# Projection and early-expert fill work interleaved with attention, and the hand-over of PSUM banks from attention to the expert phase

A Trainium2 kernel in raw Bass for eight cores, reviewed for correctness before it was run.

## The reference

~~~python
import numpy as np
import jax
import jax.numpy as jnp
def _softmax(x, axis=-1):
    return jax.nn.softmax(x, axis=axis)
def _gelu(x):
    return jax.nn.gelu(x, approximate=True)
def _silu(x):
    return jax.nn.silu(x)
def _sigmoid(x):
    return jax.nn.sigmoid(x)
def _layernorm(x, axis=-1, eps=1e-5):
    m = jnp.mean(x, axis=axis, keepdims=True)
    v = jnp.var(x, axis=axis, keepdims=True)
    return (x - m) / jnp.sqrt(v + eps)
def _scatter_add(tgt, idx, src, axis=0):
    return tgt.at[idx].add(src)
def _segment_sum(src, seg, n):
    return jax.ops.segment_sum(src, seg, n)
kernel_name = 'mk_seq_postln_d1_jaxref_1024_1cb6d5'
def setup_inputs(seed: int = 0):
    np.random.seed(seed)
    _w = jnp.asarray
    def _L0_attn_setup():
        import jax, jax.numpy as jnp
        import numpy as np
        NUM_HEADS = 16
        key = jax.random.key(seed)
        kx, kq, kk, kv = jax.random.split(key, 4)
        N, S, D = (2, 4096, 1024)
        scale = 1.0 / np.sqrt(D)
        x = jax.random.normal(kx, (N, S, D), dtype=jnp.float32)
        Wq = jax.random.normal(kq, (D, D), dtype=jnp.float32) * scale
        Wk = jax.random.normal(kk, (D, D), dtype=jnp.float32) * scale
        Wv = jax.random.normal(kv, (D, D), dtype=jnp.float32) * scale
        return {'x': x, 'Wq': Wq, 'Wk': Wk, 'Wv': Wv}
    _L0_attn_in = _L0_attn_setup()
    def _L0_ffn_setup():
        import jax, jax.numpy as jnp
        import numpy as np
        HIDDEN = 1024
        NUM_EXPERTS = 16
        TOP_K = 6
        EPS = 1e-10
        key = jax.random.key(seed)
        k1, k2, k3, k4 = jax.random.split(key, 4)
        tokens = jax.random.normal(k1, (4, 2048, HIDDEN), dtype=jnp.float32)
        bound = 1.0 / np.sqrt(HIDDEN)
        router_w = jax.random.uniform(k2, (NUM_EXPERTS, HIDDEN), jnp.float32, -bound, bound)
        router_b = jax.random.uniform(k3, (NUM_EXPERTS,), jnp.float32, -bound, bound)
        expert_w = jax.random.normal(k4, (NUM_EXPERTS, HIDDEN, HIDDEN), dtype=jnp.float32) / np.sqrt(HIDDEN)
        return {'tokens': tokens, 'router_w': router_w, 'router_b': router_b, 'expert_w': expert_w}
    _L0_ffn_in = _L0_ffn_setup()
    _d = {
        "L0_attn_x": _L0_attn_in["x"],
        "L0_attn_Wq": _L0_attn_in["Wq"],
        "L0_attn_Wk": _L0_attn_in["Wk"],
        "L0_attn_Wv": _L0_attn_in["Wv"],
        "L0_ffn_router_w": _L0_ffn_in["router_w"],
        "L0_ffn_router_b": _L0_ffn_in["router_b"],
        "L0_ffn_expert_w": _L0_ffn_in["expert_w"],
    }
    _x0 = _d["L0_attn_x"]
    _d["L0_attn_x"] = jax.random.normal(jax.random.fold_in(jax.random.key(seed), 1), (4, 4096, 1024), dtype=_x0.dtype)
    del _x0
    return _d
def reference(L0_attn_x, L0_attn_Wq, L0_attn_Wk, L0_attn_Wv, L0_ffn_router_w, L0_ffn_router_b, L0_ffn_expert_w):
    def _L0_attn_ref(x, Wq, Wk, Wv):
        import jax, jax.numpy as jnp
        import numpy as np
        NUM_HEADS = 16
        N, S, D = x.shape
        H = NUM_HEADS
        hd = D // H
        q = (x @ Wq.T).reshape(N, S, H, hd).transpose(0, 2, 1, 3)
        k = (x @ Wk.T).reshape(N, S, H, hd).transpose(0, 2, 1, 3)
        v = (x @ Wv.T).reshape(N, S, H, hd).transpose(0, 2, 1, 3)
        energy = jnp.einsum('nhqd,nhkd->nhqk', q, k)
        attn = jax.nn.softmax(energy / jnp.sqrt(jnp.float32(hd)), axis=3)
        out = jnp.einsum('nhql,nhld->nhqd', attn, v)
        return out.transpose(0, 2, 1, 3).reshape(N, S, D)
    def _L0_ffn_ref(tokens, router_w, router_b, expert_w):
        import jax, jax.numpy as jnp
        import numpy as np
        HIDDEN = 1024
        NUM_EXPERTS = 16
        TOP_K = 6
        EPS = 1e-10
        B, S, H = tokens.shape
        E = expert_w.shape[0]
        T = B * S
        logits = jnp.einsum('bsh,eh->bse', tokens, router_w) + router_b
        probs = jax.nn.softmax(logits, axis=-1)
        top_p, top_i = jax.lax.top_k(probs, TOP_K)
        top_p = top_p / (jnp.sum(top_p, axis=-1, keepdims=True) + EPS)
        x = tokens.reshape(T, H)
        flat_i = top_i.reshape(T, TOP_K)
        flat_p = top_p.reshape(T, TOP_K)
        gate = jnp.zeros((T, E), dtype=flat_p.dtype)
        gate = gate.at[jnp.arange(T)[:, None], flat_i].add(flat_p)
        acc = jnp.maximum(jnp.sum(gate, axis=-1), EPS)
        out = jnp.zeros_like(x)
        for e in range(E):
            out = out + x @ expert_w[e] * gate[:, e:e + 1]
        out = (out / acc[:, None]).reshape(B, S, H)
        out = out + EPS * jnp.sum(top_p, axis=-1, keepdims=True)
        return out
    x = L0_attn_x
    x = _layernorm(x + _L0_attn_ref(x, L0_attn_Wq, L0_attn_Wk, L0_attn_Wv), axis=-1)
    x = _layernorm(x + _L0_ffn_ref(x, L0_ffn_router_w, L0_ffn_router_b, L0_ffn_expert_w), axis=-1)
    return x
~~~

## The kernel before

This version failed with a data race:

~~~text
PsumBankConflict: PSUM bank conflict (core 0): PE WRITE(s_PS) and the earlier DVE READ(s_PS) both use PSUM bank 7, partitions 0-31, and nothing orders them: the earlier instruction is DVE instruction #377 and engine PE is only synchronized with DVE instructions through #376. Two engines may not access one 2048-byte PSUM bank within the same 32-partition quadrant at the same time, reads included and whether or not their bytes overlap (here partitions 0-127 on DVE and 0-127 on PE): the bank is one single-ported RAM per partition and the hardware does not arbitrate. On trn2 the NEFF runs to completion and NRT reports TRAINIUM_NC_ERROR_TYPE_PSUM_COLLISION (NRT_EXEC_COMPLETED_WITH_ERR, code 1004), a colliding read can return corrupted data and a colliding Activation or DVE write is mostly dropped; measured for every pairing of a PE write, an Activation read or write and a DVE read or write in one block, clean across quadrants and across banks. Order the two with a semaphore wait, or put them on different banks. (neuron-cc's scheduler fences such pairs, in a pass concourse does not run; Tile serializes the accesses to each PSUM bank.)
[cut]
~~~

~~~python
import numpy as np
import ml_dtypes
import concourse.bass as bass
import concourse.mybir as mybir
from concourse.bass_utils import run_bass_kernel_spmd
dt = mybir.dt
AF = mybir.ActivationFunctionType
ALU = mybir.AluOpType
AX = mybir.AxisListType
BF16 = ml_dtypes.bfloat16
D = 1024
SQ = 4096
TOK = 2048
NE = 16
CH = 8
NPAIR = 8
NSEC = SQ // 512
NKC = SQ // 128
NQB = TOK // 512
NT = TOK // 128
NWIN = NQB * NKC
EPS_LN = 1e-5
EPS_MOE = 1e-10
VW = 66
RING = 4
MM512 = 216.0
class Line:
    def __init__(self, sem):
        self.sem = sem
        self.n = 0
        self.fns = []
        self.passed = {}
    def do(self, fn):
        self.fns.append(fn)
    def tick(self, fn):
        self.n += 1
        self.fns.append(lambda e: fn(e).then_inc(self.sem, 1))
        return (self.sem, self.n)
    def wait(self, token):
        if token is None:
            return
        sem, v = token
        if self.passed.get(id(sem), 0) >= v:
            return
        self.passed[id(sem)] = v
        self.fns.append(lambda e: e.wait_ge(sem, v))
def build():
    nc = bass.Bass("TRN2", target_bir_lowering=False)
    d_xs = nc.dram_tensor("xs", [NSEC, 128, 4096], dt.float32, kind="ExternalInput").ap()
    d_xtm = nc.dram_tensor("xtm", [TOK, D], dt.float32, kind="ExternalInput").ap()
    d_wp = nc.dram_tensor("wp", [NPAIR, 128, 3072], dt.float32, kind="ExternalInput").ap()
    d_rw = nc.dram_tensor("rw", [128, CH * NE], dt.float32, kind="ExternalInput").ap()
    d_rb = nc.dram_tensor("rb", [128, 4 * NE], dt.float32, kind="ExternalInput").ap()
    d_ew = nc.dram_tensor("ew", [NE, 128, CH * D], dt.float32, kind="ExternalInput").ap()
    d_idb = nc.dram_tensor("idb", [128, 128], dt.bfloat16, kind="ExternalInput").ap()
    d_y = nc.dram_tensor("y", [TOK, D], dt.float32, kind="ExternalOutput").ap()
    cms = []
    def alloc(name, shape, dtype, psum=False):
        cm = nc.psum_tensor(name, shape, dtype) if psum else nc.sbuf_tensor(name, shape, dtype)
        cms.append(cm)
        return cm.__enter__()
    def mksem(name):
        cm = nc.semaphore(name)
        cms.append(cm)
        return cm.__enter__()
    idb = alloc("s_idb", [128, 128], dt.bfloat16)
    rwb = alloc("s_rwb", [128, CH * NE], dt.bfloat16)
    rb4 = alloc("s_rb4", [128, 4 * NE], dt.float32)
    XT = alloc("s_XT", [128, NSEC * 4096], dt.bfloat16)
    ACC = alloc("s_ACC", [128, NT * D], dt.float32)
    KV = alloc("s_KV", [128, 2 * (SQ + NKC * 2 * VW + TOK)], dt.bfloat16)
    WP = alloc("s_WP", [128, 2 * 3072], dt.bfloat16)
    PR = alloc("s_PR", [128, RING * 1024], dt.bfloat16)
    X1B = alloc("s_X1B", [128, 2 * D], dt.bfloat16)
    TMP = alloc("s_TMP", [128, 512], dt.float32)
    RZ = alloc("s_RZ", [128, 8], dt.float32)
    GT = alloc("s_GT", [128, NT * NE], dt.float32)
    EP2 = alloc("s_EP2", [128, NT], dt.float32)
    ST = alloc("s_ST", [128, 12], dt.float32)
    MV = alloc("s_MV", [128, NT * 2], dt.float32)
    LV = alloc("s_LV", [128, NT], dt.float32)
    RS = alloc("s_RS", [128, NT], dt.float32)
    LG = alloc("s_LG", [128, 64], dt.float32)
    EX = alloc("s_EX", [128, 64], dt.float32)
    SL = alloc("s_SL", [128, 64], dt.float32)
    M8 = alloc("s_M8", [128, 32], dt.float32)
    SM = alloc("s_SM", [128, 40], dt.float32)
    PS = alloc("s_PS", [128, 4096], dt.float32, psum=True)
    def bank(i, w=512):
        return PS[:, i * 512: i * 512 + w]
    def kt_buf(c):
        return KV[:, (c % 2) * SQ: (c % 2 + 1) * SQ]
    VOFF = 2 * SQ
    VSZ = NKC * 2 * VW
    def v_buf(c):
        return KV[:, VOFF + (c % 2) * VSZ: VOFF + (c % 2 + 1) * VSZ]
    QOFF = VOFF + 2 * VSZ
    def q_buf(c):
        return KV[:, QOFF + (c % 2) * TOK: QOFF + (c % 2 + 1) * TOK]
    def w_buf(c, m):
        o = (c % 2) * 3072 + m * 1024
        return WP[:, o: o + 1024]
    def xsec(s):
        return XT[:, s * 4096: (s + 1) * 4096]
    def acc(t, lo=0, hi=D):
        return ACC[:, t * D + lo: t * D + hi]
    X1T = XT[:, 0:NT * D]
    EWB = [XT[:, 16384:24576], XT[:, 24576:32768], KV[:, 0:8192], KV[:, 8192:16384]]
    gC = mksem("gC")
    gX = [mksem(f"gX{s}") for s in range(NSEC)]
    gW = [mksem("gW0"), mksem("gW1")]
    gE = [mksem(f"gE{i}") for i in range(4)]
    yA = mksem("yA")
    yO = mksem("yO")
    T = Line(mksem("tS"))
    V = Line(mksem("vS"))
    S = Line(mksem("sS"))
    G = Line(mksem("pS"))
    Y = Line(mksem("yS"))
    def load(line, dst, src, sem):
        line.do(lambda e: e.dma_start(out=dst, in_=src).then_inc(sem, 16))
    def vdrain():
        V.do(lambda v: v.drain())
    w_tok = {}
    x_tok = {}
    def load_w(c, gate=None):
        G.wait(gate)
        load(G, WP[:, (c % 2) * 3072: (c % 2 + 1) * 3072], d_wp[c], gW[c % 2])
        w_tok[c] = (gW[c % 2], 16 * (c // 2 + 1))
    load_w(0)
    for s in range(NSEC):
        load(G, xsec(s), d_xs[s], gX[s])
        x_tok[s] = (gX[s], 16)
        if s == 1:
            load_w(1)
        if s == 0:
            load(G, rwb[:, :], d_rw, gC)
            load(G, idb[:, :], d_idb, gC)
            load(G, rb4[:, :], d_rb, gC)
    const_tok = (gC, 48)
    for t in range(NT):
        load(Y, acc(t), d_xtm[t * 128:(t + 1) * 128, :], yA)
    x0_tok = (yA, 16 * NT)
    V.do(lambda v: v.memset(KV[:, VOFF:VOFF + 2 * VSZ], 1.0))
    vdrain()
    fu = [0]
    evac = {}
    unfinished = [False]
    k_tok, q_tok, v_tok = {}, {}, {}
    def fill_bank():
        u = fu[0]
        fu[0] += 1
        return u, 6 + u % 2
    def unit_kq(c, s, m):
        u, b = fill_bank()
        T.wait(evac.get(u - 2))
        T.wait(w_tok[c])
        T.wait(x_tok[s])
        for dc in range(CH):
            def mm(t, dc=dc):
                return t.matmul(bank(b), w_buf(c, m)[:, dc * 128:(dc + 1) * 128],
                                xsec(s)[:, dc * 512:(dc + 1) * 512],
                                start=(dc == 0), stop=(dc == CH - 1))
            unfinished[0] = dc < CH - 1
            if dc < CH - 1:
                T.do(mm)
            else:
                done = T.tick(mm)
            yield MM512
        V.wait(done)
        dst = (kt_buf(c) if m == 0 else q_buf(c))[:, s * 512:(s + 1) * 512]
        tok = V.tick(lambda v: v.tensor_copy(dst, bank(b)))
        evac[u] = tok
        (k_tok if m == 0 else q_tok)[(c, s)] = tok
    def unit_v(c, s):
        u, b = fill_bank()
        T.wait(evac.get(u - 2))
        T.wait(w_tok[c])
        T.wait(x_tok[s])
        for tt in range(4):
            for dc in range(CH):
                def mm(t, dc=dc, tt=tt):
                    return t.matmul(
                        PS[:, b * 512 + tt * 128: b * 512 + (tt + 1) * 128],
                        xsec(s)[:, dc * 512 + tt * 128: dc * 512 + (tt + 1) * 128],
                        w_buf(c, 2)[:, dc * 128:(dc + 1) * 128],
                        start=(dc == 0), stop=(dc == CH - 1))
                if (tt, dc) != (3, CH - 1):
                    T.do(mm)
                else:
                    done = T.tick(mm)
                if dc % 4 == 3:
                    yield MM512
        V.wait(done)
        dst = v_buf(c).rearrange("p (k h w) -> p k h w", h=2, w=VW)[:, s * 4:(s + 1) * 4, :, 0:64]
        src = bank(b).rearrange("p (k h w) -> p k h w", h=2, w=64)
        tok = V.tick(lambda v: v.tensor_copy(dst, src))
        evac[u] = tok
        v_tok[(c, s)] = tok
    def run(unit):
        for _ in unit:
            pass
    act = {}
    epi = {}
    pending = []
    credit = [0.0]
    def fill(ns):
        credit[0] = min(credit[0] + ns, 4 * MM512)
        while pending and credit[0] >= MM512 / 2:
            cost = next(pending[0], None)
            if cost is None:
                pending.pop(0)
            else:
                credit[0] -= cost
    def settle():
        while unfinished[0]:
            next(pending[0])
    def need(table, key):
        while key not in table:
            if next(pending[0], None) is None:
                pending.pop(0)
        return table[key]
    def split(n):
        c, w = divmod(n, NWIN)
        qb, kc = divmod(w, NKC)
        return c, qb, kc
    def scores(n):
        c, qb, kc = split(n)
        T.wait(act.get(n - 2))
        T.wait(need(k_tok, (c, kc // 4)))
        T.wait(need(q_tok, (c, qb)))
        for h in range(2):
            def mm(t, h=h):
                rows = slice(h * 64, (h + 1) * 64)
                return t.matmul(bank((n % 2) * 2 + h),
                                kt_buf(c)[rows, kc * 128:(kc + 1) * 128],
                                q_buf(c)[rows, qb * 512:(qb + 1) * 512],
                                start=True, stop=True, tile_position=(h * 64, 0))
            if h == 0:
                T.do(mm)
            else:
                done = T.tick(mm)
        S.wait(done)
        act[n] = S.tick(lambda s: s.activation(
            PR[:, (n % RING) * 1024:(n % RING + 1) * 1024],
            PS[:, (n % 2) * 1024:(n % 2 + 1) * 1024],
            AF.Exp, bias=-3.0, scale=0.125))
    def values(n):
        c, qb, kc = split(n)
        T.wait(act[n])
        T.wait(need(v_tok, (c, kc // 4)))
        if kc == 0:
            T.wait(epi.get((c * NQB + qb) - 1))
        done = None
        for h in range(2):
            for q in range(4):
                def mm(t, h=h, q=q):
                    return t.matmul(
                        PS[:, 2048 + h * 512 + q * VW: 2048 + h * 512 + q * VW + 65],
                        PR[:, (n % RING) * 1024 + h * 512 + q * 128:
                           (n % RING) * 1024 + h * 512 + (q + 1) * 128],
                        v_buf(c)[:, (kc * 2 + h) * VW: (kc * 2 + h) * VW + 65],
                        start=(kc == 0 and q == 0), stop=(kc == NKC - 1),
                        skip_group_check=True)
                if kc == NKC - 1 and h == 1 and q == 3:
                    done = T.tick(mm)
                else:
                    T.do(mm)
        if done is not None:
            epilogue(c, qb, done)
    def epilogue(c, qb, done):
        V.wait(done)
        V.wait(x0_tok)
        o = PS[:, 2048:3072].rearrange("p (h w) -> p h w", h=2)[:, :, 0:4 * VW].rearrange(
            "p h (q w) -> p h q w", w=VW)
        rz = RZ[:, :].rearrange("p (h q) -> p h q", h=2)
        V.do(lambda v: v.reciprocal(rz, o[:, :, :, 64]))
        vdrain()
        tmp = TMP[:, :].rearrange("p (h q w) -> p h q w", h=2, w=64)
        for h in range(2):
            def mul(v, h=h):
                return v.tensor_tensor(tmp[:, h], o[:, h, :, 0:64],
                                       rz[:, h].unsqueeze(2).to_broadcast([128, 4, 64]),
                                       ALU.mult)
            if h == 0:
                V.do(mul)
            else:
                epi[c * NQB + qb] = V.tick(mul)
        vdrain()
        for h in range(2):
            lo = (2 * c + h) * 64
            a = ACC[:, qb * 4 * D:(qb + 1) * 4 * D].rearrange(
                "p (q w) -> p q w", q=4)[:, :, lo:lo + 64]
            V.do(lambda v, a=a, h=h: v.tensor_tensor(a, tmp[:, h], a, ALU.add))
    x1_tok, x1t_tok, gate_tok, mv_tok, rs_tok = {}, {}, {}, {}, {}
    def mv(t, k):
        return MV[:, t * 2 + k: t * 2 + k + 1]
    def stats(t):
        vdrain()
        for k in range(2):
            V.do(lambda v, k=k: v.bn_stats(ST[:, k * 6:(k + 1) * 6], acc(t, k * 512, (k + 1) * 512)))
        vdrain()
        mv_tok[t] = V.tick(lambda v: v.bn_aggr(MV[:, t * 2: t * 2 + 2], ST[:, :]))
    def rstd(t):
        S.wait(mv_tok[t])
        S.do(lambda s: s.activation(LV[:, t:t + 1], mv(t, 1), AF.Ln, bias=eps_ap[:, :], scale=1.0))
        S.do(lambda s: s.drain())
        rs_tok[t] = S.tick(lambda s: s.activation(RS[:, t:t + 1], LV[:, t:t + 1], AF.Exp,
                                                  bias=0.0, scale=-0.5))
    eps_ap = alloc("s_eps", [128, 1], dt.float32)
    V.do(lambda v: v.memset(eps_ap[:, :], EPS_LN))
    def x1b(t):
        return X1B[:, (t % 2) * D:(t % 2 + 1) * D]
    def normal1(t):
        V.wait(rs_tok[t])
        V.wait(x1t_tok.get(t - 2))
        V.do(lambda v: v.tensor_scalar(x1b(t), acc(t), mv(t, 0), RS[:, t:t + 1],
                                       ALU.subtract, ALU.mult))
        x1_tok[t] = V.tick(lambda v: v.tensor_scalar(acc(t), acc(t), mv(t, 0), RS[:, t:t + 1],
                                                     ALU.subtract, ALU.mult))
    def turn1(t):
        T.wait(x1_tok[t])
        T.wait(const_tok)
        for half in range(2):
            u, b = fill_bank()
            T.wait(evac.get(u - 2))
            for cc in range(4):
                def mm(t_, cc=cc, half=half, b=b):
                    d0 = (half * 4 + cc) * 128
                    return t_.matmul(PS[:, b * 512 + cc * 128: b * 512 + (cc + 1) * 128],
                                     x1b(t)[:, d0:d0 + 128], idb[:, :], start=True, stop=True)
                if cc < 3:
                    T.do(mm)
                else:
                    done = T.tick(mm)
            V.wait(done)
            dst = X1T[:, t * D + half * 512: t * D + (half + 1) * 512]
            evac[u] = V.tick(lambda v, dst=dst, b=b: v.tensor_copy(dst, bank(b)))
        x1t_tok[t] = evac[u]
    lg_tok = {}
    def logits(qb):
        u, b = fill_bank()
        T.wait(evac.get(u - 2))
        T.wait(x1t_tok[qb * 4 + 3])
        for i in range(4):
            t = qb * 4 + i
            for dc in range(CH):
                def mm(t_, t=t, i=i, dc=dc):
                    return t_.matmul(PS[:, b * 512 + i * NE: b * 512 + (i + 1) * NE],
                                     X1T[:, t * D + dc * 128: t * D + (dc + 1) * 128],
                                     rwb[:, dc * NE:(dc + 1) * NE],
                                     start=(dc == 0), stop=(dc == CH - 1))
                if (i, dc) != (3, CH - 1):
                    T.do(mm)
                else:
                    done = T.tick(mm)
        V.wait(done)
        V.wait(const_tok)
        evac[u] = V.tick(lambda v: v.tensor_tensor(LG[:, :], bank(b, 64), rb4[:, :], ALU.add))
        l3 = LG[:, :].rearrange("p (i e) -> p i e", i=4)
        vdrain()
        V.do(lambda v: v.reduce_max(SM[:, 0:4], l3, axis=AX.X))
        vdrain()
        lg_tok[qb] = V.tick(lambda v: v.tensor_tensor(
            l3, l3, SM[:, 0:4].unsqueeze(2).to_broadcast([128, 4, NE]), ALU.subtract))
    ex_tok = {}
    def router_exp(qb):
        S.wait(lg_tok[qb])
        ex_tok[qb] = S.tick(lambda s: s.activation(EX[:, :], LG[:, :], AF.Exp, bias=0.0, scale=1.0))
    def gating(qb):
        V.wait(ex_tok[qb])
        e3 = EX[:, :].rearrange("p (i e) -> p i e", i=4)
        s3 = SL[:, :].rearrange("p (i e) -> p i e", i=4)
        m3 = M8[:, :].rearrange("p (i k) -> p i k", i=4)
        def sm(k):
            return SM[:, k * 4:(k + 1) * 4]
        def wide(ap):
            return ap.unsqueeze(2).to_broadcast([128, 4, NE])
        V.do(lambda v: v.reduce_sum(sm(1), e3, axis=AX.X))
        for i in range(4):
            V.do(lambda v, i=i: v.max(M8[:, i * 8:(i + 1) * 8], EX[:, i * NE:(i + 1) * NE]))
        vdrain()
        V.do(lambda v: v.reciprocal(sm(2), sm(1)))
        V.do(lambda v: v.reduce_sum(sm(3), m3[:, :, 0:6], axis=AX.X))
        V.do(lambda v: v.tensor_tensor(s3, e3, m3[:, :, 5:6].to_broadcast([128, 4, NE]), ALU.is_ge))
        vdrain()
        V.do(lambda v: v.tensor_tensor(sm(4), sm(3), sm(2), ALU.mult))
        vdrain()
        V.do(lambda v: v.tensor_scalar(sm(5), sm(4), EPS_MOE, None, ALU.add))
        vdrain()
        V.do(lambda v: v.reciprocal(sm(6), sm(5)))
        vdrain()
        V.do(lambda v: v.tensor_tensor(sm(7), sm(4), sm(6), ALU.mult))
        V.do(lambda v: v.tensor_tensor(sm(8), sm(2), sm(6), ALU.mult))
        vdrain()
        V.do(lambda v: v.tensor_scalar(EP2[:, qb * 4:(qb + 1) * 4], sm(7), EPS_MOE, None, ALU.mult))
        V.do(lambda v: v.tensor_scalar(sm(9), sm(7), EPS_MOE, None, ALU.max))
        vdrain()
        V.do(lambda v: v.reciprocal(sm(1), sm(9)))
        vdrain()
        V.do(lambda v: v.tensor_tensor(sm(3), sm(8), sm(1), ALU.mult))
        vdrain()
        V.do(lambda v: v.tensor_tensor(e3, e3, wide(sm(3)), ALU.mult))
        vdrain()
        g3 = GT[:, qb * 64:(qb + 1) * 64].rearrange("p (i e) -> p i e", i=4)
        gate_tok[qb] = V.tick(lambda v: v.tensor_tensor(g3, s3, e3, ALU.mult))
        vdrain()
    e_tok = {}
    mm_end = {}
    stt = {}
    eps_tok = {}
    early = set()
    def load_e(e, gate=None):
        G.wait(gate)
        load(G, EWB[e % 4], d_ew[e], gE[e % 4])
        e_tok[e] = (gE[e % 4], 16 * (e // 4 + 1))
    def gcol(e, t):
        return GT[:, t * NE + e: t * NE + e + 1]
    def expert_early(e, t):
        T.wait(e_tok[e])
        T.wait(x1t_tok[t])
        early.add((e, t))
        for jh in range(2):
            u, b = fill_bank()
            T.wait(evac.get(u - 2))
            for dc in range(CH):
                def mm(t_, dc=dc, jh=jh, b=b):
                    return t_.matmul(bank(b), X1T[:, t * D + dc * 128: t * D + (dc + 1) * 128],
                                     EWB[e % 4][:, dc * D + jh * 512: dc * D + (jh + 1) * 512],
                                     start=(dc == 0), stop=(dc == CH - 1))
                unfinished[0] = dc < CH - 1
                if dc < CH - 1:
                    T.do(mm)
                else:
                    done = T.tick(mm)
                yield MM512
            V.wait(done)
            V.wait(eps_tok.get(t))
            a = acc(t, jh * 512, (jh + 1) * 512)
            evac[u] = V.tick(lambda v, a=a, b=b: v.scalar_tensor_tensor(
                a, bank(b), gcol(e, t), a, ALU.mult, ALU.add))
        if e == 0:
            add_eps(t, evac[u])
    def add_eps(t, after):
        S.wait(after)
        eps_tok[t] = S.tick(lambda s: s.activation(acc(t), acc(t), AF.Identity,
                                                   bias=EP2[:, t:t + 1], scale=1.0))
    slots = [0]
    slot_free = {}
    def expert(e, t):
        i = slots[0]
        slots[0] += 1
        o = (i % 4) * 1024
        T.wait(slot_free.get(i - 4))
        T.wait(e_tok[e])
        T.wait(x1t_tok[t])
        for jh in range(2):
            for dc in range(CH):
                def mm(t_, dc=dc, jh=jh):
                    return t_.matmul(PS[:, o + jh * 512: o + (jh + 1) * 512],
                                     X1T[:, t * D + dc * 128: t * D + (dc + 1) * 128],
                                     EWB[e % 4][:, dc * D + jh * 512: dc * D + (jh + 1) * 512],
                                     start=(dc == 0), stop=(dc == CH - 1))
                if (jh, dc) != (1, CH - 1):
                    T.do(mm)
                else:
                    done = T.tick(mm)
        mm_end[e] = done
        V.wait(done)
        V.wait(gate_tok[t // 4])
        V.wait(eps_tok.get(t))
        slot_free[i] = V.tick(lambda v: v.scalar_tensor_tensor(
            acc(t), PS[:, o:o + 1024], gcol(e, t), acc(t), ALU.mult, ALU.add))
        if e == 0:
            add_eps(t, slot_free[i])
    def normal2(t):
        V.wait(rs_tok[t])
        o_tok = V.tick(lambda v: v.tensor_scalar(acc(t), acc(t), mv(t, 0), RS[:, t:t + 1],
                                                 ALU.subtract, ALU.mult))
        Y.wait(o_tok)
        load(Y, d_y[t * 128:(t + 1) * 128, :], acc(t), yO)
    later = {}
    def at(n, fn):
        later.setdefault(n, []).append(fn)
    last0 = (NPAIR - 1) * NWIN
    for qb in range(3):
        base = last0 + (qb + 1) * NKC + 5
        for i in range(4):
            t = qb * 4 + i
            at(base + 4 * i, lambda t=t: stats(t))
            at(base + 4 * i + 2, lambda t=t: rstd(t))
            at(base + 4 * i + 3, lambda t=t: normal1(t))
            at(base + 4 * i + 6, lambda t=t: turn1(t))
        at(base + 21, lambda qb=qb: logits(qb))
        at(base + 23, lambda qb=qb: router_exp(qb))
        at(base + 25, lambda qb=qb: gating(qb))
        at(base + 28, lambda qb=qb: pending.extend(
            expert_early(0, t) for t in range(qb * 4, qb * 4 + 4)))
    total = NPAIR * NWIN
    todo = []
    for n in range(total + 3):
        c, qb, kc = split(min(n, total - 1))
        w = n % NWIN
        if c == 0 and qb == 0 and kc % 4 == 0 and n < total:
            s = kc // 4
            run(unit_kq(0, s, 0))
            run(unit_v(0, s))
            if s == 0:
                run(unit_kq(0, 0, 1))
            elif s < NQB:
                run(unit_kq(0, s, 1))
        if n < total:
            if c == 0 and w == 32 or 0 < c < NPAIR - 1 and w == 4:
                for s in range(NSEC):
                    pending.append(unit_kq(c + 1, s, 0))
                    pending.append(unit_v(c + 1, s))
                    if s < NQB:
                        pending.append(unit_kq(c + 1, s, 1))
            scores(n)
            todo.append(n)
        doubles = 0
        if n >= total:
            while todo:
                values(todo.pop(0))
        else:
            while todo and todo[0] <= n - 2 and not (todo[0] % NKC == 0 and todo[0] > n - 3):
                values(todo.pop(0))
                doubles += 1
        if doubles < 2 and n < total:
            if c < NPAIR - 1:
                fill(360.0 if c == 0 else 290.0)
            else:
                fill(300.0)
        for fn in later.pop(n, []):
            settle()
            fn()
        if w == NWIN - 1 and c + 2 < NPAIR and n < total:
            run_all = list(pending)
            for unit in run_all:
                run(unit)
            pending.clear()
            load_w(c + 2, (T.sem, T.n))
        if n == last0 - 1:
            for unit in pending:
                run(unit)
            pending.clear()
            load_e(0, (T.sem, T.n))
            load_e(1)
    att_end = (T.sem, T.n)
    V.wait(att_end)
    load_e(2, att_end)
    load_e(3)
    rest = list(pending)
    pending.clear()
    for unit in rest:
        run(unit)
    T.wait(act[total - 1])
    T.wait((V.sem, V.n))
    head = [t for t in range(12) if (0, t) not in early]
    t0 = 12
    for t in range(t0, t0 + 4):
        stats(t)
        rstd(t)
        if head:
            expert(0, head.pop(0))
        normal1(t)
        if head:
            expert(0, head.pop(0))
    T.wait((V.sem, V.n))
    for t in range(t0, t0 + 4):
        turn1(t)
    logits(3)
    router_exp(3)
    gating(3)
    T.wait((V.sem, V.n))
    for t in head + list(range(12, 16)):
        expert(0, t)
    for e in range(1, NE):
        for t in range(NT):
            if (e, t) in early:
                continue
            expert(e, t)
            if e == NE - 1:
                stats(t)
                rstd(t)
                if t > 0:
                    normal2(t - 1)
        if e == 1:
            load_e(4, mm_end[0])
        if e + 3 < NE and e >= 2:
            load_e(e + 3, mm_end[e - 1])
    normal2(NT - 1)
    Y.wait((yO, 16 * NT))
    G.wait((yO, 16 * NT))
    with nc.Block() as block:
        @block.sync
        def _(e):
            for fn in Y.fns:
                fn(e)
        @block.gpsimd
        def _(e):
            for fn in G.fns:
                fn(e)
        @block.tensor
        def _(e):
            for fn in T.fns:
                fn(e)
        @block.vector
        def _(e):
            for fn in V.fns:
                fn(e)
        @block.scalar
        def _(e):
            for fn in S.fns:
                fn(e)
    for cm in cms[::-1]:
        cm.__exit__(None, None, None)
    return nc
_NC = None
def kernel(L0_attn_x, L0_attn_Wq, L0_attn_Wk, L0_attn_Wv,
           L0_ffn_router_w, L0_ffn_router_b, L0_ffn_expert_w):
    global _NC
    x = np.ascontiguousarray(np.asarray(L0_attn_x, dtype=np.float32))
    def by_pair(w):
        wt = np.asarray(w, np.float32).T.reshape(CH, 128, NPAIR, 128)
        return wt.transpose(2, 1, 0, 3)
    wp = np.ascontiguousarray(np.stack(
        [by_pair(L0_attn_Wk), by_pair(L0_attn_Wq), by_pair(L0_attn_Wv)], axis=2
    ).reshape(NPAIR, 128, 3072))
    rw = np.ascontiguousarray(np.asarray(L0_ffn_router_w, np.float32).T.reshape(
        CH, 128, NE).transpose(1, 0, 2).reshape(128, CH * NE))
    rb = np.ascontiguousarray(np.broadcast_to(
        np.tile(np.asarray(L0_ffn_router_b, np.float32), 4), (128, 4 * NE)))
    ew = np.ascontiguousarray(np.asarray(L0_ffn_expert_w, np.float32).reshape(
        NE, CH, 128, D).transpose(0, 2, 1, 3).reshape(NE, 128, CH * D))
    idb = np.eye(128, dtype=BF16)
    in_maps = []
    for core in range(8):
        n, h = core // 2, core % 2
        own = x[n, h * TOK:(h + 1) * TOK]
        other = x[n, (1 - h) * TOK:(2 - h) * TOK]
        xa = np.concatenate([own, other], axis=0).reshape(NSEC, 512, CH, 128)
        in_maps.append({
            "xs": np.ascontiguousarray(xa.transpose(0, 3, 2, 1).reshape(NSEC, 128, 4096)),
            "xtm": np.ascontiguousarray(own),
            "wp": wp, "rw": rw, "rb": rb, "ew": ew, "idb": idb,
        })
    if _NC is None:
        _NC = build()
    res = run_bass_kernel_spmd(_NC, in_maps, core_ids=list(range(8)))
    out = np.concatenate([r["y"] for r in res.results], axis=0)
    return out.reshape(4, SQ, D)
~~~

## The change

Fill units now emit their PSUM evacuation together with their last matmul, before giving control back. Whatever takes the next fill bank therefore finds the evacuation token it must wait for. In the tail, the blanket waits of the tensor engine on everything the vector engine has issued are replaced by a token per PSUM slot. Expert 1 on the first tokens runs in three slots while the last four token tiles are normalised, transposed and routed, and a fourth slot opens once the fill banks are free.

~~~diff
--- before.py
+++ after.py
@@ -165,14 +165,16 @@
             if dc < CH - 1:
                 T.do(mm)
             else:
                 done = T.tick(mm)
-            yield MM512
+            if dc < CH - 1:
+                yield MM512
         V.wait(done)
         dst = (kt_buf(c) if m == 0 else q_buf(c))[:, s * 512:(s + 1) * 512]
         tok = V.tick(lambda v: v.tensor_copy(dst, bank(b)))
         evac[u] = tok
         (k_tok if m == 0 else q_tok)[(c, s)] = tok
+        yield MM512
     def unit_v(c, s):
         u, b = fill_bank()
         T.wait(evac.get(u - 2))
         T.wait(w_tok[c])
@@ -188,16 +190,18 @@
                 if (tt, dc) != (3, CH - 1):
                     T.do(mm)
                 else:
                     done = T.tick(mm)
-                if dc % 4 == 3:
+                unfinished[0] = (tt, dc) != (3, CH - 1)
+                if dc % 4 == 3 and unfinished[0]:
                     yield MM512
         V.wait(done)
         dst = v_buf(c).rearrange("p (k h w) -> p k h w", h=2, w=VW)[:, s * 4:(s + 1) * 4, :, 0:64]
         src = bank(b).rearrange("p (k h w) -> p k h w", h=2, w=64)
         tok = V.tick(lambda v: v.tensor_copy(dst, src))
         evac[u] = tok
         v_tok[(c, s)] = tok
+        yield MM512
     def run(unit):
         for _ in unit:
             pass
     act = {}
@@ -432,27 +436,30 @@
                 if dc < CH - 1:
                     T.do(mm)
                 else:
                     done = T.tick(mm)
-                yield MM512
+                if dc < CH - 1:
+                    yield MM512
             V.wait(done)
             V.wait(eps_tok.get(t))
             a = acc(t, jh * 512, (jh + 1) * 512)
             evac[u] = V.tick(lambda v, a=a, b=b: v.scalar_tensor_tensor(
                 a, bank(b), gcol(e, t), a, ALU.mult, ALU.add))
-        if e == 0:
-            add_eps(t, evac[u])
+            if e == 0 and jh == 1:
+                add_eps(t, evac[u])
+            yield MM512
     def add_eps(t, after):
         S.wait(after)
         eps_tok[t] = S.tick(lambda s: s.activation(acc(t), acc(t), AF.Identity,
                                                    bias=EP2[:, t:t + 1], scale=1.0))
     slots = [0]
+    nslots = [3]
     slot_free = {}
     def expert(e, t):
-        i = slots[0]
+        i = slots[0] % nslots[0]
         slots[0] += 1
-        o = (i % 4) * 1024
-        T.wait(slot_free.get(i - 4))
+        o = i * 1024
+        T.wait(slot_free.get(i))
         T.wait(e_tok[e])
         T.wait(x1t_tok[t])
         for jh in range(2):
             for dc in range(CH):
@@ -553,30 +560,29 @@
     rest = list(pending)
     pending.clear()
     for unit in rest:
         run(unit)
-    T.wait(act[total - 1])
-    T.wait((V.sem, V.n))
-    head = [t for t in range(12) if (0, t) not in early]
-    t0 = 12
-    for t in range(t0, t0 + 4):
+    slot_free.update({0: act[total - 2], 1: act[total - 1], 2: epi[NPAIR * NQB - 1]})
+    head = [(e, t) for e in range(2) for t in range(12) if (e, t) not in early]
+    def ahead():
+        if head:
+            expert(*head[0])
+            early.add(head.pop(0))
+    for t in range(12, 16):
         stats(t)
         rstd(t)
-        if head:
-            expert(0, head.pop(0))
+        ahead()
         normal1(t)
-        if head:
-            expert(0, head.pop(0))
-    T.wait((V.sem, V.n))
-    for t in range(t0, t0 + 4):
         turn1(t)
+    ahead()
     logits(3)
     router_exp(3)
+    ahead()
     gating(3)
-    T.wait((V.sem, V.n))
-    for t in head + list(range(12, 16)):
-        expert(0, t)
-    for e in range(1, NE):
+    ahead()
+    slot_free[3] = evac[fu[0] - 1]
+    nslots[0] = 4
+    for e in range(NE):
         for t in range(NT):
             if (e, t) in early:
                 continue
             expert(e, t)
~~~

## The check

The check is the build for the chip, then a run in the instruction-level simulator with its race detector on. The run must end, and the outputs must be finite and agree with the reference within bounds. The ways it can end:

A. it passes
B. a data race: two accesses to the same memory (SBUF, PSUM or DRAM) that nothing orders, a PSUM bank conflict among them
C. a semaphore race: a wait that different increments can meet, or an increment or clear that is not ordered with a wait and can change what the wait sees
D. deadlock or hang: instructions wait on each other for ever, whether the build finds the cycle, the simulator stops, or the run times out
E. NaN or inf turns up in an output or on the way
F. wrong values: finite, but they differ from the reference by more than the check allows
G. a read of memory that was never written or still holds another tile's data, or an access out of bounds
H. the build refuses the kernel: no space, an operand or instruction that the hardware rules do not allow, or a check of the builder such as low-precision accumulation
I. the chip stops the program with an error

## The review, before the run

**Fill banks 6 and 7 (the reported conflict).** A unit used to yield after its last matmul with `unfinished[0]` false and `evac[u]` still unset. `turn1` could then take u+1 and u+2. The late evacuation of u landed on DVE behind the copy of u+2, so u+4 waited on an older DVE instruction. That matches "#377, synchronized through #376".

Now `unit_kq`, `unit_v` and `expert_early` all register `evac[u]` before the yield that leaves `unfinished[0]` false. `settle()` drives any open unit to that point before a scheduled function runs. Between the halves of `expert_early` nothing is open, and the second half calls `fill_bank()` only when resumed. `T.wait(evac.get(u - 2))` therefore always finds its token. `unit_v` still yields eight times (7 + 1), so pacing is unchanged.

**PSUM hand-over in the tail.** `total` is 1024.
- Slot 0 is banks 0-1, last read by `act[1022]`.
- Slot 1 is banks 2-3, last read by `act[1023]`.
- Slot 2 is banks 4-5, last read under `epi[31]`. That tick is on the second multiply, behind the reciprocal and the first multiply.

The `slot_free.update` line names exactly these three tokens.

**Slot count.** The last `expert_early` group is appended at last0+129, inside `range(total + 3)`, and `rest` runs it. All (0, t<12) are then early, so `head` is (1, 0..11). `ahead()` is called seven times, using slots 0,1,2,0,1,2,0. `slots[0]` is then 7, and 7 % 4 = 3. The next expert takes banks 6-7 behind `slot_free[3] = evac[fu[0] - 1]`, the `LG` read of `logits(3)`. The last `turn1` copy sits earlier on the same counter. The following indices 0, 1, 2 each hold the tick of their last reader. No fill unit runs after the switch.

**X1B.** `normal1(14)` needs `x1t_tok[12]`. With `turn1(t)` inside the loop that token exists, and likewise 13 for t = 15. In the earlier order `.get` returned None here, so the move closes a second hazard.

**ACC.** `expert(1, t)` runs `V.wait(eps_tok.get(t))`, and `eps_tok` for t<12 comes from `expert_early`. Tiles 12-15 get theirs from `expert(0, t)` before `expert(1, t)`. `add_eps` waits on the second half's tick, which also covers the first half.

**Expert weights.**
- `mm_end[0]` is set by `expert(0, 12..15)`, behind every early reader of `EWB[0]`, before `load_e(4, mm_end[0])`.
- `mm_end[1]` is overwritten by `expert(1, 15)` before `load_e(5, ...)`, so the ahead calls do not leave a stale gate.
- `EWB[2]` and `EWB[3]` overlay K and V, and are gated by `att_end`, after the last ticked values matmul. They end at column 16384, below `QOFF` = 16640.
- The second load on each `gE` semaphore is issued only after the first was waited on.

**Deadlock.** Every wait names a tick or DMA emitted earlier in Python order, so the engine lists cannot form a cycle. Compute counters have one incrementer each.

**DVE chains.** `gating`, `logits` and `stats` place `vdrain()` between dependent operations. `LG` and `EX` reuse is ordered by `ex_tok` and `lg_tok`. Second-layer `RS` writes follow `normal1` through `mv_tok`, and `MV` writes follow it through the `vdrain()` calls in `stats`.

**Uninitialised reads and layouts.** The logits read covers exactly 64 written columns. The V buffers are set to 1.0 first, which supplies the row-sum column. Values matmuls clear their bank once, at q == 0, as the PSUM page of the Trainium skill permits for disjoint columns. The K/Q/V, `X1T` and expert layouts agree with the host packing.

**Least trusted place.** The router takes bf16 operands. Logit error is roughly 0.001-0.002 against a mean gap near 0.1 at the sixth/seventh boundary, so about one or two tokens in a hundred may choose another sixth expert. Each flip moves a row by roughly 0.15 rms. In aggregate this is about 0.02 relative, which a tight bound could reject. The tail expert loop also lies beyond the point where the earlier run stopped.

A 0.78, B 0.07, C 0.01, D 0.02, E 0.01, F 0.08, G 0.01, H 0.01, I 0.01

Forecast: A

## The result

The version passed the check. It also gave the right result on a Trainium2 chip.

## Why

**Fill banks 6 and 7.** The printed failure can be counted out of the earlier code. Leave drains and waits out of the DVE numbering, which is an inference that the match supports.
- Before the last pair's first epilogue there are 2 memsets, 160 unit evacuations and 28 epilogues of 5, which makes 302.
- The next epilogue brings it to 307. The first token group adds 28 (four tiles of 3 statistics, 2 normalisations and 2 copies), 3 for `logits` and 19 for `gating`: 357. The second epilogue makes 362.
- Then come `stats(4)`, `normal1(4)` and `stats(5)` with 8, and the four evacuations of `expert_early` for tiles 0 and 1: 374.

At trip `last0 + 75`, `settle()` ran tile 2's first half to its last matmul and stopped there, because the yield came before the evacuation. Fill units 0 to 168 had gone to projections, `turn1` and `logits`, and 169 to 172 to tiles 0 and 1. The parked unit is therefore 173, in bank 6 + 173 % 2 = 7.

`turn1(4)` took units 174 and 175, with copies #375 and #376. Unit 175 asked for `evac.get(173)`, received None, and overwrote the unread product in bank 7. Unit 173's evacuation then became #377. Unit 177, also in bank 7, waited only for `evac[175]`, which is #376. Bank, reader and synchronisation point all equal the message.

The new code puts the last matmul, `V.wait(done)` and `evac[u] = V.tick(...)` in one uninterrupted step, and yields afterwards. When `settle()` returns, the token exists, so `T.wait(evac.get(u - 2))` is a real wait. Leaving out the `if dc < CH - 1:` guard on the yield in `expert_early` would bring the old parking point back.

**X1B in the tail.** The earlier tail normalised tiles 12 to 15 before any `turn1`. `normal1(14)` then found no `x1t_tok[12]` and would have overwritten tile 12's buffer before its transpose; tile 15 would have done the same to tile 13. The earlier run stopped at the bank conflict, so this was never seen. With `turn1(t)` in the same loop, `V.wait(x1t_tok.get(t - 2))` holds.

**Slots in the tail.** `slot_free.update(...)` seeds slots 0 and 1 with the last two exponentials and slot 2 with the last epilogue multiply. These are the last readers of banks 0-1, 2-3 and 4-5. All twelve early tiles of expert 0 are done, so the seven `ahead()` calls run expert 1 on tiles 0 to 6 in slots 0,1,2,0,1,2,0. The counter is then 7, and 7 % 4 = 3. Slot 3 opens behind `evac[fu[0] - 1]`, the evacuation of `logits(3)`; the last `turn1` copy has an earlier value of the same semaphore. Raising `nslots` to 4 before the loop would have sent the fourth `ahead()` to banks 6-7 with no token, while `turn1(15)` and `logits(3)` still had to use them as fill banks.

**Accumulator and weights.** `V.wait(eps_tok.get(t))` orders each later expert behind `add_eps`. Expert 1's early calls do not leave a stale gate: `mm_end[1]` is overwritten by `expert(1, 15)` before `load_e(5, ...)` uses it.

**Not settled.** No run isolates the tail changes: tokens without the moved `turn1`, or the old tail with the repaired yields, were not run. The error margin against the bound, including top-6 choices changed by the bf16 router, is not printed.

## On a chip

A simulator pass checks one model of timing and arithmetic; the Trainium skill's PSUM page says colliding reads near the edge of an overlap can be wrong even without an error, and its ScalarE page gives `Exp` a measured error of up to 165 ULP for inputs in [1, 2). Here the chip also gave the right result, which closes the question for that run and those inputs, not for every timing.

## The review in hindsight

The forecast was right. The step that decided it is "A unit used to yield after its last matmul with `unfinished[0]` false and `evac[u]` still unset", followed by the check that all three generators now register the token first. Counting the DVE instructions and fill units bears this out: unit 173, bank 7, reader #377, wait on #376.

The review wrote "That matches" without showing that count, so the mechanism was plausible there rather than shown. It also described only the missed ordering of u+4. It left out that unit u+2 had already overwritten u's product, so the earlier version would have lost data as well.

The X1B finding was a real gain, since it named a fault that the earlier run never reached. The router figures, "about one or two tokens in a hundred" and "about 0.02 relative", were estimates that no printed run confirms or refutes; the bound was met.

## What to carry to other kernels

Where generators interleave work on several engines and publish a token for a shared bank, check that no yield lies between the last producer instruction and the publication of the reader's token. A lookup such as `.get(u - 2)` turns a missing token into no wait at all, so list every point at which it can return None. When a blanket wait is replaced by a token per buffer, name the last access to each bank on every other engine and recount the slot index across any change of the modulus. A run that stops at its first race says nothing about the code behind it.
